# A change to a kernel

A Trainium2 kernel in Tile. Each change is traced through the code before it is run; then its result is given, and at the end why.

## The kernel

This version passes the check below. Parts that the changes do not touch are left out, as marked.

~~~python
from contextlib import ExitStack
import concourse.bass as bass
import concourse.tile as tile
from concourse import mybir
from concourse.masks import make_identity
from concourse._compat import with_exitstack
F32 = mybir.dt.float32
BF16 = mybir.dt.bfloat16
I32 = mybir.dt.int32
AF = mybir.ActivationFunctionType
ALU = mybir.AluOpType
AX = mybir.AxisListType
PSUM = bass.MemoryType.PSUM
DRAM = bass.MemoryType.DRAM
P = 128
D = 256
KC = D // P
E = 8
# ... lines 19 to 23 left out
H = 16
HD = 16
HS = 32
# ... lines 27 to 29 left out
DI = 512
NDC = DI // P
NS = 16
RK = 64
TAPS = 4
class Net:
    def __init__(self, ctx, tc, B, T):
        self.tc, self.nc = tc, tc.nc
        self.B, self.T = B, T
        self.N = B * T
        self.NT = T // P
        self.C = self.N // P
        self.K = self.N // E
        self.KT = self.K // P
        nc = self.nc
        cp = ctx.enter_context(tc.tile_pool(name="consts", bufs=1))
        self.cp = cp
        self.ident = cp.tile([P, P], F32, name="ident")
        make_identity(nc, self.ident)
        self.ones = cp.tile([P, P], F32, name="ones")
        nc.gpsimd.memset(self.ones, 1.0)
        self.eps5 = cp.tile([P, 1], F32, name="eps5")
        nc.gpsimd.memset(self.eps5, 1e-5)
        self.eps6 = cp.tile([P, 1], F32, name="eps6")
        nc.gpsimd.memset(self.eps6, 1e-6)
    def stats(self, pool, x, eps):
        nc, NT = self.nc, self.NT
        st = pool.tile([P, NT, 6], F32, name="ln_st")
        mv = pool.tile([P, NT, 2], F32, name="ln_mv")
        for c in range(NT):
            nc.vector.bn_stats(st[:, c, :], x[:, c, :])
        for c in range(NT):
            nc.vector.bn_aggr(mv[:, c, :], st[:, c, :])
        sd = pool.tile([P, NT], F32, name="ln_sd")
        nc.scalar.activation(sd, mv[:, :, 1], AF.Sqrt, bias=eps)
        rs = pool.tile([P, NT], F32, name="ln_rs")
        nc.vector.reciprocal(rs, sd)
        return mv, rs
    def normalise(self, pool, out, x, eps):
        mv, rs = self.stats(pool, x, eps)
        for c in range(self.NT):
            self.nc.vector.tensor_scalar(
                out[:, c, 0:D], x[:, c, :], mv[:, c, 0:1], rs[:, c : c + 1], ALU.subtract, ALU.mult
            )
    def transposed(self, ps, x, put, tag):
        nc = self.nc
        for c0 in range(0, self.NT, 2):
            pt = ps.tile([P, KC, 2 * P], F32, name=f"tr_{tag}", tag=tag)
            for k in range(KC):
                for c in range(2):
                    nc.tensor.transpose(
                        pt[:, k, c * P : (c + 1) * P], x[:, c0 + c, k * P : (k + 1) * P], self.ident
                    )
            put(c0 * P, 2 * P, pt)
class Moe:
    def __init__(self, ctx, net, Wr, br, W_up, b_up, W_down, b_down):
        self.net, nc = net, net.nc
        self.W_up, self.b_up, self.W_down, self.b_down = W_up, b_up, W_down, b_down
        cp = net.cp
        C = net.C
        self.wr = cp.tile([P, KC, E], F32, name="wr")
        nc.sync.dma_start(self.wr, Wr.rearrange("(k p) e -> p k e", p=P))
        self.br = cp.tile([P, E], F32, name="br")
        nc.sync.dma_start(self.br, br.partition_broadcast(P))
        self.before = cp.tile([P, P], F32, name="before")
        nc.gpsimd.memset(self.before, 1.0)
        nc.gpsimd.affine_select(
            self.before, self.before, [[1, P]], ALU.is_gt, 0.0, base=0, channel_multiplier=-1
        )
        ii = cp.tile([P, P], I32, name="ii")
        nc.gpsimd.iota(ii, [[1, P]], base=0, channel_multiplier=0)
        self.col = cp.tile([P, P], F32, name="col")
        nc.vector.tensor_copy(self.col, ii)
        ip = cp.tile([P, 1], I32, name="ip")
        nc.gpsimd.iota(ip, [[0, 1]], base=0, channel_multiplier=1)
        self.row = cp.tile([P, 1], F32, name="row")
        nc.vector.tensor_copy(self.row, ip)
        self.cont = cp.tile([P, E, C], F32, name="cont")
        nc.gpsimd.memset(self.cont, 1.0)
        nc.gpsimd.memset(self.cont[:, :, 0:1], 0.0)
    def front(self, pool, ps, x, b, rows, S, tag):
        for _ in self.steps_front(pool, ps, x, b, rows, S, tag):
            pass
    def steps_front(self, pool, ps, x, b, rows, S, tag, big=None):
        net, nc = self.net, self.net.nc
        NT, T = net.NT, net.T
        r = pool.tile([P, NT, ROW], F32, name="moe_r")
        net.normalise(pool, r, x, net.eps5)
        xT = (big or pool).tile([P, KC, T], F32, name="moe_xT", tag="big")
        yield
        for c0 in range(0, NT, 2):
            pt = ps.tile([P, KC, 2 * P], F32, name="tr_moe", tag=tag)
# ... lines 122 to 162 left out
    def choose(self, S, idx):
        net, nc, tc = self.net, self.net.nc, self.net.tc
        C, K, KT = net.C, net.K, net.KT
        with tc.tile_pool(name="ch", bufs=1) as pool, tc.tile_pool(
            name="ch2", bufs=2
        ) as two, tc.tile_pool(name="ch_ps", bufs=2, space=PSUM) as ps, tc.tile_pool(
            name="ch_acc", bufs=2, space=PSUM
        ) as psa:
            thr = pool.tile([P, E], I32, name="thr")
            nc.vector.memset(thr, 0)
            for bit in range(29, -1, -1):
# ... lines 174 to 183 left out
                keep = two.tile([P, E], I32, name="keep")
# ... lines 185 to 187 left out
            def counted(m, name):
                pw = ps.tile([P, E, C], F32, name=f"pw_{name}", tag="ps")
                nc.tensor.matmul(pw, self.before, m, start=True, stop=True)
                pt = ps.tile([P, E, C], F32, name=f"pt_{name}", tag="ps")
# ... lines 192 to 211 left out
            feq, _ = counted(eq, "eq")
# ... lines 213 to 218 left out
            at, _ = counted(sel, "sel")
# ... lines 220 to 262 left out
                two_parts = two.tile([P, 2 * KT], F32, name="parts")
# ... lines 264 to 268 left out
    def experts(self, rows, idx, acc):
        net, nc, tc = self.net, self.net.nc, self.net.tc
        K, KT = net.K, net.KT
        HALF = min(512, K)
        with tc.tile_pool(name="ex_w", bufs=2) as wp, tc.tile_pool(
            name="ex_t", bufs=2 * KT
        ) as tp, tc.tile_pool(name="ex_m", bufs=2) as mp, tc.tile_pool(
            name="ex_o", bufs=4
        ) as op, tc.tile_pool(name="ex_pt", bufs=2, space=PSUM) as pst, tc.tile_pool(
            name="ex_pm", bufs=3, space=PSUM
        ) as psm, tc.tile_pool(name="ex_po", bufs=3, space=PSUM) as pso:
            for e in range(E):
# ... lines 281 to 311 left out
                for j in range(0, KT, 2):
                    pt = pst.tile([P, KC, 2 * P], F32, name="pt")
# ... lines 314 to 321 left out
                for t0 in range(0, K, HALF):
                    for n, (f0, fw) in enumerate(FCH):
# ... lines 324 to 329 left out
                        nc.scalar.activation(
                            mid[0:fw, n, t0 : t0 + HALF], pm[0:fw, :], AF.Silu,
                            bias=bu[0:fw, n : n + 1],
                        )
                for j in range(KT):
                    po = pso.tile([P, D], F32, name="po")
# ... lines 336 to 350 left out
class Attention:
    W = 512
    def __init__(self, net, pool, w_qkv, w_out, b_out):
        self.net, nc = net, net.nc
        T, W = net.T, self.W
        self.wq = pool.tile([P, KC, H, HS], F32, name="wq")
        self.wk = pool.tile([P, KC, H, HS], F32, name="wk")
        for w, c0 in ((self.wq, 0), (self.wk, D)):
            nc.gpsimd.memset(w, 0.0)
            for k in range(KC):
                nc.sync.dma_start(
                    w[:, k, :, 0:HD],
                    w_qkv[k * P : (k + 1) * P, c0 : c0 + D].rearrange("p (h d) -> p h d", d=HD),
                )
        self.wv = pool.tile([P, KC, D], F32, name="wv")
        nc.sync.dma_start(self.wv, w_qkv[:, 2 * D : 3 * D].rearrange("(k p) d -> p k d", p=P))
        self.wo = pool.tile([P, KC, D], F32, name="wo")
        nc.sync.dma_start(self.wo, w_out.rearrange("(k p) d -> p k d", p=P))
        self.bo = pool.tile([1, D], F32, name="bo")
        nc.sync.dma_start(self.bo, b_out.unsqueeze(0))
        self.one_row = pool.tile([P, HG, HS], F32, name="one_row")
        nc.gpsimd.memset(self.one_row, 0.0)
        nc.gpsimd.memset(self.one_row[:, :, HD : HD + 1], 1.0)
        pk = net.cp.tile([P, 1], F32, name="one_col")
        nc.gpsimd.memset(pk, 0.0)
        self.one_col = pk
        self.mask = pool.tile([P, W], F32, name="mask")
        nc.gpsimd.memset(self.mask, 0.0)
        nc.gpsimd.affine_select(
            self.mask[:, W - P : W], self.mask[:, W - P : W], [[-1, P]], ALU.is_ge, MASK,
            base=0, channel_multiplier=1,
        )
        self.mx, self.va = [], []
        for i in range(2):
            m = pool.tile([P, net.NT, HG, HS], F32, name=f"mx{i}")
            nc.gpsimd.memset(m, 0.0)
            self.mx.append(m)
            v = pool.tile([P, net.NT, H, HS], F32, name=f"at_v{i}")
            nc.gpsimd.memset(v, 0.0)
            nc.gpsimd.memset(v[:, :, :, HD : HD + 1], 1.0)
            self.va.append(v)
        self.rows = [(i, k0, min((i + 1) * P, k0 + W)) for i in range(net.NT)
                     for k0 in range(0, (i + 1) * P, W)]
        self.cols = [(a, j) for a in range(0, T, W) for j in range((a + W) // P)]
    def ones_at_16(self, ps):
        nc = self.net.nc
        pt = ps.tile([P, P], F32, name="oc", tag="s")
        nc.tensor.transpose(pt, self.one_row.rearrange("p h s -> p (h s)"), self.net.ident)
        nc.vector.tensor_copy(self.one_col, pt[:, 0:1])
    def steps_in(self, q, pools, load):
        net, nc = self.net, self.net.nc
        q.x = pools["x"].tile([P, net.NT, D], F32, name="xt")
        load(q.x)
        xn = pools["big"].tile([P, net.NT, D], F32, name="at_xn", tag="big")
        net.normalise(pools["sm"], xn, q.x, net.eps5)
        q.xT = pools["xT"].tile([P, KC, net.T], F32, name="at_xT")
        yield
        for c0 in range(0, net.NT, 2):
            pt = pools["ps"].tile([P, KC, 2 * P], F32, name="tr", tag="s")
# ... lines 410 to 418 left out
        for c0 in range(0, net.NT, 2):
            pv = pools["ps"].tile([P, 2, D], F32, name="pv", tag="s")
# ... lines 421 to 430 left out
    def steps_qk(self, q, g, pools):
        net, nc = self.net, self.net.nc
        T, W = net.T, self.W
# ... lines 434 to 436 left out
        for t0 in range(0, T, W):
            for w, dst in ((self.wq, qT), (self.wk, kT)):
                pq = pools["ps"].tile([P, W], F32, name="pq", tag="s")
# ... lines 440 to 454 left out
            s = pools["ps"].tile([P, self.W], F32, name=name, tag="s")
# ... lines 456 to 458 left out
    def maxima(self, pools, unit, q, g, s):
        nc, W = self.net.nc, self.W
        i, k0, k1 = unit
        w, mx = k1 - k0, self.mx[g % 2]
        for h, sh in s.items():
# ... lines 464 to 466 left out
            else:
                junk = pools["junk"].tile([P, W], F32, name="junk")
                nc.vector.tensor_tensor_reduce(
                    junk[:, 0:w], sh[:, 0:w], self.mask[:, W - w : W], 1.0,
                    q.part[h] if k0 else -3e38, ALU.add, ALU.max, mx[:, i, h, HD : HD + 1],
                )
    def less_max(self, pools, q, g, a):
        net, nc, W = self.net, self.net.nc, self.W
        pm = pools["ps"].tile([P, W], F32, name="pm", tag="s")
        for n in range(W // P):
            nc.tensor.transpose(
                pm[:, n * P : (n + 1) * P],
                self.mx[g % 2][:, a // P + n, :, :].rearrange("p h s -> p (h s)"), net.ident,
# ... lines 480 to 482 left out
        nc.vector.scalar_tensor_tensor(
            q.qm[g][:, a : a + W], pm, -1.0, q.qk[g][0][:, a : a + W], ALU.mult, ALU.add
        )
    def weights(self, pools, unit, s, pT):
        nc, W = self.net.nc, self.W
        a, j = unit
        w = W - max(0, j * P - a)
        for h, sh in s.items():
            nc.scalar.activation(pT[:, h, 0:w], sh[:, 0:w], AF.Exp, scale=1.0 / HD**0.5)
# ... lines 492 to 498 left out
    def sums(self, pools, unit, q, g, pT):
        nc, W = self.net.nc, self.W
        a, j = unit
        if j == 0:
            q.po[g, a] = pools["po"].tile([P, W], F32, name="po")
        o = max(0, j * P - a)
        for h in range(HG):
            nc.tensor.matmul(
                q.po[g, a][h * HS : (h + 1) * HS, o:W], self.va[q.b % 2][:, j, g * HG + h, :],
                pT[:, h, 0 : W - o], start=(j == 0), stop=(j == (a + W) // P - 1),
            )
        if j == (a + W) // P - 1:
            q.so[g, a] = pools["so"].tile([P, W], F32, name="so")
            nc.scalar.copy(q.so[g, a], q.po.pop((g, a)))
    def divided(self, pools, q, g, a):
        net, nc, W = self.net, self.net.nc, self.W
        so, nt, i0 = q.so.pop((g, a)), W // P, a // P
        if g == 0 and a == 0:
            q.on = pools["on"].tile([P, net.NT, D], F32, name="at_on")
        pn = pools["ps"].tile([P, nt, HG, HS], F32, name="pn", tag="s")
        for i in range(nt):
            nc.tensor.transpose(
                pn[:, i, :, :].rearrange("p h s -> p (h s)"), so[:, i * P : (i + 1) * P],
                net.ident,
# ... lines 523 to 525 left out
        nc.vector.tensor_tensor(
# ... lines 527 to 529 left out
            pn[:, :, :, 0:HD], ri.to_broadcast([P, nt, HG, HD]), ALU.mult,
        )
    def steps_out(self, q, pools, store):
        net, nc = self.net, self.net.nc
        oT = pools["big"].tile([P, KC, net.T], F32, name="at_oT", tag="big")
        for c0 in range(0, net.NT, 2):
            pt = pools["ps"].tile([P, KC, 2 * P], F32, name="tro", tag="s")
            for k in range(KC):
                for c in range(2):
                    nc.tensor.transpose(
                        pt[:, k, c * P : (c + 1) * P], q.on[:, c0 + c, k * P : (k + 1) * P],
                        net.ident,
                    )
            nc.scalar.copy(oT[:, :, c0 * P : (c0 + 2) * P], pt)
            yield
        for c0 in range(0, net.NT, 2):
            po = pools["ps"].tile([P, 2, D], F32, name="pr", tag="s")
            for c in range(2):
                nc.tensor.matmul(po[:, c, :], net.ones[0:1, :], self.bo, start=True, stop=False)
                for k in range(KC):
                    nc.tensor.matmul(
                        po[:, c, :], oT[:, k, (c0 + c) * P : (c0 + c + 1) * P], self.wo[:, k, :],
                        start=False, stop=(k == KC - 1),
                    )
            nc.vector.tensor_tensor(
                q.x[:, c0 : c0 + 2, :], q.x[:, c0 : c0 + 2, :], po, ALU.add
            )
            yield
        yield from store(q.x, q.b)
    class Sequence:
        def __init__(self, b):
            self.b, self.qk, self.qm, self.po, self.so, self.part = b, {}, {}, {}, {}, {}
    def run(self, pools, load, store):
        net = self.net
        self.ones_at_16(pools["ps"])
        seqs = [self.Sequence(b) for b in range(net.B)]
        groups = [(q, g) for q in seqs for g in range(NG)]
        LAG, U = 2, len(self.rows)
        def drain(steps):
            for _ in steps:
                pass
        def take(steps, n):
            for _ in range(n):
                next(steps, None)
        first = self.steps_in(seqs[0], pools, lambda x: load(x, 0))
        drain(first)
        drain(self.steps_qk(seqs[0], 0, pools))
        behind = []
        ins = outs = iter(())
# ... lines 579 to 581 left out
        for t in range(len(groups) + 1):
# ... lines 583 to 585 left out
            if now and now[1] == 2 and now[0].b + 1 < net.B:
                ins = self.steps_in(
                    seqs[now[0].b + 1], pools, lambda x, b=now[0].b + 1: load(x, b)
                )
            if now and now[1] == NG - 1:
                drain(ins)
            qk = self.steps_qk(nxt[0], nxt[1], pools) if nxt else iter(())
            for u in range(U):
# ... lines 594 to 599 left out
                if old:
# ... lines 601 to 603 left out
                    def cols_of(r, a=a, j=j, q0=q0, okT=okT, oqm=oqm):
                        return okT[r, j * P : (j + 1) * P], oqm[r, q0 : a + self.W]
                    pT = pools["pT"].tile([P, HG, self.W], F32, name="pT")
# ... lines 607 to 613 left out
                if old:
                    self.causal(self.cols[u], pT)
                    behind.append((self.cols[u], old[0], old[1], pT))
                while len(behind) > LAG:
                    sums_of(behind.pop(0))
                if u == 1 and old:
                    self.less_max(pools, old[0], old[1], self.W)
                if u == 3 and t > 1:
                    self.divided(pools, *groups[t - 2], self.W)
                    if groups[t - 2][1] == NG - 1:
                        outs = self.steps_out(groups[t - 2][0], pools, store)
                if u == 5 and now:
                    self.less_max(pools, now[0], now[1], 0)
                if u == 7 and old:
                    self.divided(pools, old[0], old[1], 0)
                if u in (2, 4, 8, 10):
                    take(qk, 1)
                take(ins, 1)
                take(outs, 1)
        while behind:
            sums_of(behind.pop(0))
# ... lines 635 to 717 stand in the diff
        self.taps = pool.tile([P, NDC, TAPS], F32, name="taps")
# ... lines 719 to 846 stand in the diff
    tc: tile.TileContext,
    x: bass.AP,
    w_qkv: bass.AP,
    w_out: bass.AP,
    b_out: bass.AP,
    Wr: bass.AP,
    br: bass.AP,
    W_up: bass.AP,
    b_up: bass.AP,
    W_down: bass.AP,
    b_down: bass.AP,
    ln_gamma: bass.AP,
    ln_beta: bass.AP,
    in_proj_t: bass.AP,
    conv_w: bass.AP,
    conv_b: bass.AP,
    x_proj_t: bass.AP,
    dt_proj_t: bass.AP,
    dt_proj_b: bass.AP,
    A_log: bass.AP,
    Dp: bass.AP,
    out_proj_t: bass.AP,
    Wr_t: bass.AP,
    Wk_t: bass.AP,
    Wv_t: bass.AP,
    mu_r: bass.AP,
    mu_k: bass.AP,
    out: bass.AP,
):
    nc = tc.nc
    B, T, _ = x.shape
    net = Net(ctx, tc, B, T)
    N, NT = net.N, net.NT
# ... lines 880 to 882 left out
    dram1 = ctx.enter_context(tc.tile_pool(name="dram1", bufs=1, space=DRAM))
    dram2 = ctx.enter_context(tc.tile_pool(name="dram2", bufs=2, space=DRAM))
    acc = [dram1.tile([N, D], F32, name=f"acc{i}") for i in range(2)]
# ... lines 886 to 888 left out
    def pool_in(st, name, bufs, **kw):
        return st.enter_context(tc.tile_pool(name=name, bufs=bufs, **kw))
    xf, of_out = x.rearrange("b t d -> (b t) d"), out.rearrange("b t d -> (b t) d")
    with ExitStack() as st:
        at = Attention(net, pool_in(st, "at_w", 1), w_qkv, w_out, b_out)
        with ExitStack() as ph:
            pool = pool_in(ph, "f", 2)
            ps = pool_in(ph, "f_ps", 3, space=PSUM)
            for b in range(B):
                xt = pool.tile([P, NT, D], F32, name="xt")
                nc.sync.dma_start(xt, of(xf, b))
                moe.front(pool, ps, xt, b, rows[0], S, "mm")
                nc.sync.dma_start(of(acc[0], b), xt)
        moe.choose(S, idx)
        moe.experts(rows[0], idx, acc[0])
        with ExitStack() as ph:
            pools = {
                "x": pool_in(ph, "at_x", 2), "big": pool_in(ph, "at_big", 2),
                "xT": pool_in(ph, "at_xT", 2), "qk": pool_in(ph, "at_qk", 3),
                "qm": pool_in(ph, "at_qm", 2), "pT": pool_in(ph, "at_pT", 4),
                "so": pool_in(ph, "at_so", 2), "on": pool_in(ph, "at_on", 1),
                "sm": pool_in(ph, "at_sm", 2),
                "junk": pool_in(ph, "at_junk", 1),
                "ps": pool_in(ph, "at_ps", 7, space=PSUM),
                "po": pool_in(ph, "at_po", 1, space=PSUM),
            }
            front = pool_in(ph, "at_f", 1)
            def load(xt, b):
                nc.sync.dma_start(xt, of(acc[0], b))
            def store(xt, b):
                nc.sync.dma_start(of(acc[1], b), xt)
                yield from moe.steps_front(
                    front, pools["ps"], xt, b, rows[1], S, "s", pools["big"]
                )
# ... lines 923 to 950 stand in the diff
    "L1_attn_ln_beta", "L1_attn_in_proj_w", "L1_attn_conv_w", "L1_attn_conv_b",
    "L1_attn_x_proj_w", "L1_attn_dt_proj_w", "L1_attn_dt_proj_b", "L1_attn_A_log", "L1_attn_D",
    "L1_attn_out_proj_w", "L1_ffn_W_r", "L1_ffn_W_k", "L1_ffn_W_v", "L1_ffn_mu_r", "L1_ffn_mu_k",
]
_TRANSPOSED = {
    "L1_attn_in_proj_w", "L1_attn_x_proj_w", "L1_attn_dt_proj_w", "L1_attn_out_proj_w",
    "L1_ffn_W_r", "L1_ffn_W_k", "L1_ffn_W_v",
}
_OUTS = [((8, 1024, 256), "float32")]
def kernel(**inputs):
    import numpy as _np
    import concourse.bacc as _bacc
    import concourse.tile as _tile
    from concourse import mybir as _mybir
    from concourse.bass_utils import run_bass_kernel_spmd as _run
    nc = _bacc.Bacc("TRN2", target_bir_lowering=False, num_devices=1)
    arrays, args = {}, []
    for name in _INS:
        a = _np.asarray(inputs[name])
        a = _np.ascontiguousarray(a.T if name in _TRANSPOSED else a)
        arrays[f"in_{name}_dram"] = a
        args.append(nc.dram_tensor(f"in_{name}_dram", a.shape, _mybir.dt.from_np(a.dtype), kind="ExternalInput").ap())
    for i, (shape, dtype) in enumerate(_OUTS):
        dt = _mybir.dt.from_np(_np.dtype(dtype))
        args.append(nc.dram_tensor(f"out_{i}_dram", shape, dt, kind="ExternalOutput").ap())
# ... lines 976 to 980 left out
~~~

## The check

Each version is built for the chip and then run in the instruction-level simulator with its race detector on. The run must end, and the outputs must be finite and agree with the reference within bounds. A version can fail by a data race, a semaphore race, a deadlock, NaN or inf, wrong values, a read of memory that it has not written, or a refusal by the build. The simulator fills memory that was never written with NaN and refuses most reads of bytes that still belong to an earlier tile. Tile gives a tile its slot at its first write; tiles of one tag take their slots in the order in which the code first writes them, while other ready work may be reordered; a deadlock over slots is found when the kernel is built.

## Change 1, to the kernel above

~~~diff
--- before.py
+++ after.py
@@ -635,83 +635,33 @@
         self.divided(pools, *groups[-1], self.W)
         drain(outs)
         drain(self.steps_out(groups[-1][0], pools, store))
-class ChannelMix:
-    def __init__(self, net, pool, Wr_t, Wk_t, Wv_t, mu_r, mu_k):
-        self.net, nc = net, net.nc
-        self.w = []
-        for n, w in (("cm_wr", Wr_t), ("cm_wk", Wk_t), ("cm_wv", Wv_t)):
-            t = pool.tile([P, KC, D], F32, name=n)
-            nc.sync.dma_start(t, w.rearrange("(k p) d -> p k d", p=P))
-            self.w.append(t)
-        self.mu = []
-        for n, m in (("cm_mr", mu_r), ("cm_mk", mu_k)):
-            t = pool.tile([P, KC], F32, name=n)
-            nc.sync.dma_start(t, m.rearrange("(k p) -> p k", p=P))
-            self.mu.append(t)
-    def sequence(self, pools, x):
-        net, nc = self.net, self.net.nc
-        T = net.T
-        HALF = min(512, T)
-        wr, wk, wv = self.w
-        mr, mk = self.mu
-        pool, small, ps = pools
-        xn = pool.tile([P, net.NT, D], F32, name="tok")
-        net.normalise(small, xn, x, net.eps5)
-        xT = pool.tile([P, KC, 1 + T], F32, name="feat")
-        nc.gpsimd.memset(xT[:, :, 0:1], 0.0)
-        net.transposed(
-            ps, xn, lambda t0, w, p: nc.scalar.copy(xT[:, :, 1 + t0 : 1 + t0 + w], p), "mm"
-        )
-        for t0 in range(0, T, HALF):
-            prev = xT[:, :, t0 : t0 + HALF]
-            xk = pool.tile([P, KC, HALF], F32, name="xk")
-            nc.vector.tensor_tensor(xk, xT[:, :, t0 + 1 : t0 + 1 + HALF], prev, ALU.subtract)
-            xr = pool.tile([P, KC, HALF], F32, name="xr")
-            for dst, m in ((xr, mr), (xk, mk)):
-                for k in range(KC):
-                    nc.vector.scalar_tensor_tensor(
-                        dst[:, k, :], xk[:, k, :], m[:, k : k + 1], prev[:, k, :],
-                        ALU.mult, ALU.add,
-                    )
-            ka = pool.tile([P, KC, HALF], F32, name="ka")
-            for m in range(KC):
-                pk = ps.tile([P, HALF], F32, name="pk", tag="mm")
-                for k in range(KC):
-                    nc.tensor.matmul(
-                        pk, wk[:, k, m * P : (m + 1) * P], xk[:, k, :],
-                        start=(k == 0), stop=(k == KC - 1),
-                    )
-                nc.scalar.activation(ka[:, m, :], pk, AF.Relu)
-                nc.vector.tensor_tensor(ka[:, m, :], ka[:, m, :], ka[:, m, :], ALU.mult)
-            for i in range(0, HALF, P):
-                c = (t0 + i) // P
-                pr = ps.tile([P, D], F32, name="pr", tag="mm")
-                for k in range(KC):
-                    nc.tensor.matmul(
-                        pr, xr[:, k, i : i + P], wr[:, k, :], start=(k == 0), stop=(k == KC - 1)
-                    )
-                r = small.tile([P, D], F32, name="cm_r")
-                nc.scalar.activation(r, pr, AF.Sigmoid)
-                pv = ps.tile([P, D], F32, name="pv", tag="mm")
-                for k in range(KC):
-                    nc.tensor.matmul(
-                        pv, ka[:, k, i : i + P], wv[:, k, :], start=(k == 0), stop=(k == KC - 1)
-                    )
-                t = small.tile([P, D], F32, name="cm_t")
-                nc.vector.scalar_tensor_tensor(t, pv, 0.5, r, ALU.mult, ALU.mult)
-                nc.gpsimd.tensor_tensor(x[:, c, :], x[:, c, :], t, ALU.add)
-class Mamba:
-    def __init__(self, net, pool, ln_gamma, ln_beta, in_t, conv_w, conv_b, xp_t, dtp_t, dtp_b,
-                 A_log, Dp, out_t):
+class Layer1:
+    W = 512
+    SLOTS = 5
+    def __init__(self, net, pool, Wr_t, Wk_t, Wv_t, mu_r, mu_k, ln_gamma, ln_beta, in_t, conv_w,
+                 conv_b, xp_t, dtp_t, dtp_b, A_log, Dp, out_t):
         self.net, nc = net, net.nc
         def column(name, ap, n):
             t = pool.tile([P, n], F32, name=name)
             nc.sync.dma_start(t, ap.rearrange("(c p) -> p c", p=P))
             return t
+        self.mixed = {}
+        for n, w, mu in (("r", Wr_t, mu_r), ("k", Wk_t, mu_k)):
+            m = column(f"cm_m{n}", mu, KC)
+            w0 = pool.tile([P, KC, D], F32, name=f"cm_w{n}0")
+            nc.sync.dma_start(w0, w.rearrange("(k p) d -> p k d", p=P))
+            w1 = pool.tile([P, KC, D], F32, name=f"cm_w{n}1")
+            n1 = pool.tile([P, KC], F32, name=f"cm_n{n}")
+            nc.vector.tensor_scalar(n1, m, -1.0, 1.0, ALU.mult, ALU.add)
+            for k in range(KC):
+                nc.vector.tensor_scalar(w1[:, k, :], w0[:, k, :], n1[:, k : k + 1], None, ALU.mult)
+                nc.vector.tensor_scalar(w0[:, k, :], w0[:, k, :], m[:, k : k + 1], None, ALU.mult)
+            self.mixed[n] = (w1, w0)
+        self.wv = pool.tile([P, KC, D], F32, name="cm_wv")
+        nc.sync.dma_start(self.wv, Wv_t.rearrange("(k p) d -> p k d", p=P))
         self.gamma = column("ln_g", ln_gamma, KC)
         self.beta = column("ln_b", ln_beta, KC)
         self.conv_b = column("conv_b", conv_b, NDC)
-        self.dt_b = column("dt_b", dtp_b, NDC)
         self.skip = column("skip", Dp, NDC)
         self.w_in = pool.tile([P, KC, 2 * DI], F32, name="w_in")
         nc.sync.dma_start(self.w_in, in_t.rearrange("(k p) e -> p k e", p=P))
@@ -719,128 +669,360 @@
         nc.sync.dma_start(self.taps, conv_w.rearrange("(c p) o k -> p c (o k)", p=P))
         self.w_x = pool.tile([P, NDC, RK + 2 * NS], F32, name="w_x")
         nc.sync.dma_start(self.w_x, xp_t.rearrange("(c p) e -> p c e", p=P))
-        self.w_dt = pool.tile([RK, DI], F32, name="w_dt")
-        nc.sync.dma_start(self.w_dt, dtp_t)
+        self.w_dt = pool.tile([RK + 1, DI], F32, name="w_dt")
+        nc.sync.dma_start(self.w_dt[0:RK, :], dtp_t)
+        nc.sync.dma_start(self.w_dt[RK : RK + 1, :], dtp_b.unsqueeze(0))
         self.w_out = pool.tile([P, NDC, D], F32, name="w_out")
         nc.sync.dma_start(self.w_out, out_t.rearrange("(c p) e -> p c e", p=P))
         self.A = pool.tile([P, NDC, NS], F32, name="A")
         nc.sync.dma_start(self.A, A_log.rearrange("(c p) n -> p c n", p=P))
         nc.scalar.activation(self.A, self.A, AF.Exp)
         nc.vector.tensor_scalar(self.A, self.A, -1.0, None, ALU.mult)
-    def softplus(self, small, out, v, b):
+    def tables(self):
+        self.net.nc.scalar.preload_act_table_set("natural_log_exp_and_others")
+    def rsqrt(self, small, v, name):
         nc = self.net.nc
-        w = v.shape[-1]
-        e = small.tile([P, w], F32, name="sp_e")
-        nc.scalar.activation(e, v, AF.Abs, bias=b)
-        nc.scalar.activation(e, e, AF.Exp, scale=-1.0)
-        e1 = small.tile([P, w], F32, name="sp_e1")
-        nc.vector.tensor_scalar(e1, e, 1.0, None, ALU.add)
-        l = small.tile([P, w], F32, name="sp_l")
-        nc.scalar.activation(l, e1, AF.Ln)
-        nc.vector.scalar_tensor_tensor(e1, e1, -1.0, e, ALU.add, ALU.subtract)
-        nc.vector.tensor_tensor(l, l, e1, ALU.subtract)
-        nc.vector.tensor_scalar(out, v, b, 0.0, ALU.add, ALU.max)
-        nc.vector.tensor_tensor(out, out, l, ALU.add)
-    def sequence(self, pools, x):
+        s = list(v.shape)
+        r = small.tile(s, F32, name=f"{name}_r")
+        nc.scalar.activation(r, v, AF.Ln)
+        nc.scalar.activation(r, r, AF.Exp, scale=-0.5)
+        t = small.tile(s, F32, name=f"{name}_t")
+        nc.vector.tensor_tensor(t, r, r, ALU.mult)
+        nc.vector.tensor_tensor(t, t, v, ALU.mult)
+        nc.vector.tensor_scalar(t, t, -0.5, 1.5, ALU.mult, ALU.add)
+        nc.vector.tensor_tensor(r, r, t, ALU.mult)
+        return r
+    def stats(self, small, x, keep):
+        nc, NT = self.net.nc, self.net.NT
+        st = small.tile([P, NT, 6], F32, name="ln_st")
+        mv = small.tile([P, NT, 2], F32, name="ln_mv")
+        for c0 in range(0, NT, 4):
+            for c in range(c0, c0 + 4):
+                nc.vector.bn_stats(st[:, c, :], x[:, c, :])
+            for c in range(c0, c0 + 4):
+                nc.vector.bn_aggr(mv[:, c, :], st[:, c, :])
+            yield
+        keep.append(mv)
+    def turned(self, pools, x, scale, offset, put):
         net, nc = self.net, self.net.nc
-        NT, T = net.NT, net.T
-        HALF = min(512, T)
-        pool, dpool, small, bp, sc, ps, psy, dram = pools
-        halves = [slice(t0, t0 + HALF) for t0 in range(0, T, HALF)]
-        xn = pool.tile([P, NT, D], F32, name="xn", tag="tok")
-        net.normalise(small, xn, x, net.eps5)
-        nc.gpsimd.tensor_tensor(x, x, xn, ALU.add)
-        net.normalise(small, xn, xn, net.eps6)
-        hT = pool.tile([P, KC, 1 + T], F32, name="hT", tag="feat")
+        for c0 in range(0, net.NT, 2):
+            xn = pools["xn"].tile([P, 2, D], F32, name="xn")
+            for c in range(2):
+                nc.scalar.activation(
+                    xn[:, c, :], x[:, c0 + c, :], AF.Identity,
+                    bias=offset[:, c0 + c : c0 + c + 1], scale=scale[:, c0 + c : c0 + c + 1],
+                )
+            pt = pools["ps"].tile([P, KC, 2 * P], F32, name="tr", tag="mm")
+            for k in range(KC):
+                for c in range(2):
+                    nc.tensor.transpose(
+                        pt[:, k, c * P : (c + 1) * P], xn[:, c, k * P : (k + 1) * P], net.ident
+                    )
+            put(c0 * P, 2 * P, pt)
+            yield
+    def steps_mix(self, pools, x):
+        net, nc = self.net, self.net.nc
+        T, W, NT = net.T, self.W, net.NT
+        small, ps = pools["small"], pools["ps"]
+        keep = []
+        yield from self.stats(small, x, keep)
+        mv, = keep
+        ve = small.tile([P, NT], F32, name="cm_ve")
+        nc.vector.tensor_scalar(ve, mv[:, :, 1], 1e-5, None, ALU.add)
+        rs = self.rsqrt(small, ve, "cm")
+        off = small.tile([P, NT], F32, name="cm_off")
+        nc.vector.scalar_tensor_tensor(off, mv[:, :, 0], -1.0, rs, ALU.mult, ALU.mult)
+        xT = pools["mixT"].tile([P, KC, 1 + T], F32, name="mixT")
+        nc.gpsimd.memset(xT[:, :, 0:1], 0.0)
+        yield
+        yield from self.turned(
+            pools, x, rs, off,
+            lambda t0, w, p: nc.scalar.copy(xT[:, :, 1 + t0 : 1 + t0 + w], p),
+        )
+        for t0 in range(0, T, W):
+            ka = pools["ka"].tile([P, KC, W], F32, name="ka", tag="ka")
+            for m in range(KC):
+                pk = ps.tile([P, W], F32, name="pk", tag="mm")
+                for k in range(KC):
+                    for late, w in enumerate(self.mixed["k"]):
+                        nc.tensor.matmul(
+                            pk, w[:, k, m * P : (m + 1) * P],
+                            xT[:, k, t0 + late : t0 + late + W],
+                            start=(k + late == 0), stop=(k + late == KC),
+                        )
+                nc.scalar.activation(ka[:, m, :], pk, AF.Relu)
+                nc.scalar.activation(ka[:, m, :], ka[:, m, :], AF.Square)
+                yield
+            for i in range(0, W, 2 * P):
+                c = (t0 + i) // P
+                pr = ps.tile([P, 2, D], F32, name="pr", tag="mm")
+                for j in range(2):
+                    for k in range(KC):
+                        for late, w in enumerate(self.mixed["r"]):
+                            s = t0 + i + j * P + late
+                            nc.tensor.matmul(
+                                pr[:, j, :], xT[:, k, s : s + P], w[:, k, :],
+                                start=(k + late == 0), stop=(k + late == KC),
+                            )
+                r = pools["r"].tile([P, 2, D], F32, name="cm_r")
+                nc.scalar.activation(r, pr, AF.Sigmoid)
+                self.tables()
+                pv = ps.tile([P, 2, D], F32, name="pv", tag="mm")
+                for j in range(2):
+                    for k in range(KC):
+                        nc.tensor.matmul(
+                            pv[:, j, :], ka[:, k, i + j * P : i + (j + 1) * P], self.wv[:, k, :],
+                            start=(k == 0), stop=(k == KC - 1),
+                        )
+                nc.vector.scalar_tensor_tensor(r, pv, 0.5, r, ALU.mult, ALU.mult)
+                nc.gpsimd.tensor_tensor(x[:, c : c + 2, :], x[:, c : c + 2, :], r, ALU.add)
+                yield
+    def steps_before(self, q, pools, load):
+        net, nc = self.net, self.net.nc
+        T, W, NT = net.T, self.W, net.NT
+        small, ps = pools["small"], pools["ps"]
+        q.x = pools["x"].tile([P, NT, D], F32, name="xt")
+        load(q.x)
+        yield
+        yield from self.steps_mix(pools, q.x)
+        keep = []
+        yield from self.stats(small, q.x, keep)
+        mv, = keep
+        ve = small.tile([P, NT], F32, name="n_ve")
+        nc.vector.tensor_scalar(ve, mv[:, :, 1], 1e-5, None, ALU.add)
+        r = self.rsqrt(small, ve, "n")
+        v2 = small.tile([P, NT], F32, name="n_v2")
+        nc.vector.tensor_tensor(v2, r, r, ALU.mult)
+        nc.vector.tensor_tensor(v2, v2, mv[:, :, 1], ALU.mult)
+        nc.vector.tensor_scalar(v2, v2, 1e-6, None, ALU.add)
+        r2 = self.rsqrt(small, v2, "n2")
+        nc.vector.tensor_tensor(r2, r2, r, ALU.mult)
+        off = small.tile([P, NT], F32, name="n_off")
+        nc.vector.scalar_tensor_tensor(off, mv[:, :, 0], -1.0, r, ALU.mult, ALU.mult)
+        off2 = small.tile([P, NT], F32, name="n_off2")
+        nc.vector.scalar_tensor_tensor(off2, mv[:, :, 0], -1.0, r2, ALU.mult, ALU.mult)
+        up = small.tile([P, NT], F32, name="n_up")
+        nc.vector.tensor_scalar(up, r, 1.0, None, ALU.add)
+        q.hT = pools["hT"].tile([P, KC, T], F32, name="hT")
+        yield
         def put(t0, w, p):
             for k in range(KC):
                 nc.scalar.activation(
-                    hT[:, k, t0 : t0 + w], p[:, k, :], AF.Identity,
+                    q.hT[:, k, t0 : t0 + w], p[:, k, :], AF.Identity,
                     bias=self.beta[:, k : k + 1], scale=self.gamma[:, k : k + 1],
                 )
-        net.transposed(ps, xn, put, "mm")
-        def in_proj(e0, t):
-            pu = ps.tile([P, HALF], F32, name="pu", tag="mm")
-            for k in range(KC):
-                nc.tensor.matmul(
-                    pu, self.w_in[:, k, e0 : e0 + P], hT[:, k, t],
-                    start=(k == 0), stop=(k == KC - 1),
-                )
-            return pu
-        uc, zs, delta, du = [], [], [], []
+        yield from self.turned(pools, q.x, r2, off2, put)
+        for c0 in range(0, NT, 4):
+            for c in range(c0, c0 + 4):
+                nc.gpsimd.tensor_scalar(
+                    q.x[:, c, :], q.x[:, c, :], up[:, c : c + 1], off[:, c : c + 1],
+                    ALU.mult, ALU.add,
+                )
+            yield
+        q.uc = []
         for c in range(NDC):
-            u = small.tile([P, TAPS - 1 + T], F32, name="u")
+            u = pools["u"].tile([P, TAPS - 1 + T], F32, name="u")
             nc.gpsimd.memset(u[:, 0 : TAPS - 1], 0.0)
-            z = dpool.tile([P, T], F32, name="zs")
-            zs.append(z)
-            for t in halves:
-                pu = in_proj(c * P, t)
-                nc.scalar.copy(u[:, TAPS - 1 + t.start : TAPS - 1 + t.stop], pu)
-            for t in halves:
-                pz = in_proj(DI + c * P, t)
-                nc.scalar.activation(z[:, t], pz, AF.Silu)
-            o = dpool.tile([P, T], F32, name="uc")
-            uc.append(o)
+            for t0 in range(0, T, W):
+                nc.scalar.copy(
+                    u[:, TAPS - 1 + t0 : TAPS - 1 + t0 + W], self.in_proj(q, ps, c * P, t0)
+                )
+                yield
+            o = pools["uc"].tile([P, T], F32, name="uc")
             w = self.taps[:, c, :]
-            nc.vector.tensor_scalar(o, u[:, 0:T], w[:, 0:1], None, ALU.mult)
+            nc.scalar.mul(o, u[:, 0:T], w[:, 0:1])
             for k in range(1, TAPS):
-                nc.vector.scalar_tensor_tensor(
-                    o, u[:, k : k + T], w[:, k : k + 1], o, ALU.mult, ALU.add
-                )
+                yield
+                tap = pools["ka"].tile([P, T], F32, name="tap", tag="ka")
+                nc.scalar.mul(tap, u[:, k : k + T], w[:, k : k + 1])
+                nc.gpsimd.tensor_tensor(o, o, tap, ALU.add)
             nc.scalar.activation(o, o, AF.Silu, bias=self.conv_b[:, c : c + 1])
-        xd = pool.tile([RK + 2 * NS, T], F32, name="xd")
-        for t in halves:
-            px = ps.tile([RK + 2 * NS, HALF], F32, name="px", tag="mm")
+            self.tables()
+            q.uc.append(o)
+            yield
+    def steps_low(self, q, pools):
+        net, nc = self.net, self.net.nc
+        T, W, ps = net.T, self.W, pools["ps"]
+        q.xd = pools["xd"].tile([RK + 1, T], F32, name="xd")
+        nc.gpsimd.memset(q.xd[RK : RK + 1, :], 1.0)
+        q.bc = pools["dram"].tile([2, NS, T], F32, name="bc")
+        for t0 in range(0, T, W):
+            px = ps.tile([RK + 2 * NS, W], F32, name="px", tag="mm")
             for c in range(NDC):
                 nc.tensor.matmul(
-                    px, self.w_x[:, c, :], uc[c][:, t], start=(c == 0), stop=(c == NDC - 1)
-                )
-            nc.scalar.copy(xd[:, t], px)
-        bc = dram.tile([2, NS, T], F32, name="bc")
-        nc.sync.dma_start(bc.rearrange("a n t -> (a n) t"), xd[RK : RK + 2 * NS, :])
-        for c in range(NDC):
-            dl = dpool.tile([P, T], F32, name="delta")
-            delta.append(dl)
-            for t in halves:
-                pd = ps.tile([P, HALF], F32, name="pd", tag="mm")
+                    px, self.w_x[:, c, :], q.uc[c][:, t0 : t0 + W],
+                    start=(c == 0), stop=(c == NDC - 1),
+                )
+            nc.scalar.copy(q.xd[0:RK, t0 : t0 + W], px[0:RK, :])
+            bch = pools["bch"].tile([RK + 2 * NS, W], F32, name="bch")
+            nc.scalar.copy(bch[RK : RK + 2 * NS, :], px[RK : RK + 2 * NS, :])
+            nc.sync.dma_start(
+                q.bc[:, :, t0 : t0 + W].rearrange("a n t -> (a n) t"), bch[RK : RK + 2 * NS, :]
+            )
+            yield
+        q.sent = True
+        yield from self.steps_delta(q, 0, pools)
+    def in_proj(self, q, ps, e0, t0):
+        pu = ps.tile([P, self.W], F32, name="pu", tag="mm")
+        for k in range(KC):
+            self.net.nc.tensor.matmul(
+                pu, self.w_in[:, k, e0 : e0 + P], q.hT[:, k, t0 : t0 + self.W],
+                start=(k == 0), stop=(k == KC - 1),
+            )
+        return pu
+    def steps_delta(self, q, c, pools):
+        net, nc = self.net, self.net.nc
+        T, W = net.T, self.W
+        dl = pools["delta"].tile([P, T], F32, name="delta")
+        e = du = pools["du"].tile([P, T], F32, name="du")
+        for t0 in range(0, T, W):
+            pd = pools["ps"].tile([P, W], F32, name="pd", tag="mm")
+            nc.tensor.matmul(
+                pd, self.w_dt[:, c * P : (c + 1) * P], q.xd[:, t0 : t0 + W], start=True, stop=True
+            )
+            nc.scalar.copy(dl[:, t0 : t0 + W], pd)
+            nc.scalar.activation(e[:, t0 : t0 + W], pd, AF.Abs)
+            yield
+        nc.scalar.activation(e, e, AF.Exp, scale=-1.0)
+        e1 = pools["sp1"].tile([P, T], F32, name="sp_e1")
+        nc.scalar.activation(e1, e, AF.Identity, bias=net.ones[:, 0:1])
+        nc.vector.scalar_tensor_tensor(e, e1, -1.0, e, ALU.add, ALU.subtract)
+        nc.scalar.activation(e1, e1, AF.Ln)
+        yield
+        nc.gpsimd.tensor_tensor(e1, e1, e, ALU.subtract)
+        yield
+        nc.vector.scalar_tensor_tensor(dl, dl, 0.0, e1, ALU.max, ALU.add)
+        nc.gpsimd.tensor_tensor(du, dl, q.uc[c], ALU.mult)
+        q.delta[c], q.du[c] = dl, du
+        yield
+    def steps_gate(self, q, c, pools):
+        nc = self.net.nc
+        z = pools["zs"].tile([P, self.net.T], F32, name="zs")
+        for t0 in range(0, self.net.T, self.W):
+            pz = self.in_proj(q, pools["ps"], DI + c * P, t0)
+            nc.scalar.activation(z[:, t0 : t0 + self.W], pz, AF.Silu)
+            self.tables()
+            if t0 + self.W >= self.net.T:
+                q.zs = z
+            yield
+    def steps_behind(self, q, pools, store):
+        net, nc = self.net, self.net.nc
+        for c0 in range(0, net.NT, 2):
+            po = pools["ps"].tile([P, 2, D], F32, name="pp", tag="mm")
+            for j in range(2):
+                for c in range(NDC):
+                    nc.tensor.matmul(
+                        po[:, j, :], q.uc[c][:, (c0 + j) * P : (c0 + j + 1) * P],
+                        self.w_out[:, c, :], start=(c == 0), stop=(c == NDC - 1),
+                    )
+            nc.vector.tensor_tensor(
+                q.x[:, c0 : c0 + 2, :], q.x[:, c0 : c0 + 2, :], po, ALU.add
+            )
+            yield
+        yield from self.steps_mix(pools, q.x)
+        store(q.x)
+        yield
+    class Sequence:
+        def __init__(self, b):
+            self.b, self.delta, self.du, self.sent = b, {}, {}, False
+    def run(self, pools, load, store):
+        net, nc = self.net, self.net.nc
+        T, W = net.T, self.W
+        seqs = [self.Sequence(b) for b in range(net.B)]
+        order = [
+            (b, c, n) for b in range(net.B) for c in range(NDC)
+            for n in (range(NS) if c % 2 == 0 else range(NS - 1, -1, -1))
+        ]
+        uses = {}
+        for i, (b, c, n) in enumerate(order):
+            uses.setdefault((b, n), []).append(i)
+        held = {}
+        def next_use(key, i):
+            return min((j for j in uses[key] if j > i), default=len(order))
+        def fetch(i, ready):
+            for j in range(i + 1, len(order)):
+                b, c, n = order[j]
+                if any(k == (b, n) for k, _ in held.values()):
+                    continue
+                if b not in ready:
+                    return False
+                free = [s for s in range(self.SLOTS) if s not in held]
+                if free:
+                    s = free[0]
+                else:
+                    s = max(held, key=lambda s: next_use(held[s][0], i))
+                    if next_use(held[s][0], i) <= j:
+                        return False
+                t = pools["bc"].tile([P, 2, T], F32, name=f"bc{s}")
+                nc.sync.dma_start(t, seqs[b].bc[:, n, :].partition_broadcast(P))
+                held[s] = ((b, n), t)
+                return True
+            return False
+        def drain(steps):
+            for _ in steps:
+                pass
+        self.tables()
+        drain(self.steps_before(seqs[0], pools, lambda x: load(x, 0)))
+        drain(self.steps_low(seqs[0], pools))
+        ready = {0}
+        while fetch(-1, ready):
+            pass
+        side = iter(())
+        for i, (b, c, n) in enumerate(order):
+            q = seqs[b]
+            k = i % NS
+            if k == 0:
+                if c == NDC - 1 and b + 1 < net.B:
+                    drain(side)
+                    side = self.steps_low(seqs[b + 1], pools)
+                if c == 0:
+                    parts = []
+                    if b > 0:
+                        parts.append(self.steps_behind(
+                            seqs[b - 1], pools, lambda x, b=b - 1: store(x, b)
+                        ))
+                    if b + 1 < net.B:
+                        parts.append(self.steps_before(
+                            seqs[b + 1], pools, lambda x, b=b + 1: load(x, b)
+                        ))
+                    side = (None for p in parts for _ in p)
+                gate = self.steps_gate(q, c, pools)
+                more = self.steps_delta(q, c + 1, pools) if c + 1 < NDC else iter(())
+                py = pools["y"].tile([P, T], F32, name="y")
+            bc = next(t for key, t in held.values() if key == (b, n))
+            h = pools["h"].tile([P, T], F32, name="h")
+            nc.scalar.activation(h, q.delta[c], AF.Exp, scale=self.A[:, c, n : n + 1])
+            dbu = pools["dbu"].tile([P, T], F32, name="dbu")
+            nc.gpsimd.tensor_tensor(dbu, q.du[c], bc[:, 0, :], ALU.mult)
+            nc.vector.tensor_tensor_scan(h, h, dbu, 0.0, ALU.mult, ALU.add)
+            hc = pools["hc"].tile([P, T], F32, name="hc")
+            nc.vector.tensor_tensor(hc, h, bc[:, 1, :], ALU.mult)
+            for t0 in range(0, T, W):
                 nc.tensor.matmul(
-                    pd, self.w_dt[:, c * P : (c + 1) * P], xd[0:RK, t], start=True, stop=True
-                )
-                self.softplus(small, dl[:, t], pd, self.dt_b[:, c : c + 1])
-            d = dpool.tile([P, T], F32, name="du")
-            du.append(d)
-            nc.gpsimd.tensor_tensor(d, dl, uc[c], ALU.mult)
-        for c0 in range(0, NDC, 2):
-            two = range(c0, c0 + 2)
-            py = {c: psy.tile([P, T], F32, name=f"y{c - c0}") for c in two}
-            for n in range(NS):
-                b = bp.tile([P, 2, T], F32, name="b")
-                nc.sync.dma_start(b, bc[:, n, :].partition_broadcast(P))
-                for c in two:
-                    dA = sc.tile([P, T], F32, name="dA")
-                    nc.scalar.activation(dA, delta[c], AF.Exp, scale=self.A[:, c, n : n + 1])
-                    dbu = sc.tile([P, T], F32, name="dbu")
-                    nc.gpsimd.tensor_tensor(dbu, du[c], b[:, 0, :], ALU.mult)
-                    h = sc.tile([P, T], F32, name="h")
-                    nc.vector.tensor_tensor_scan(h, dA, dbu, 0.0, ALU.mult, ALU.add)
-                    nc.vector.tensor_tensor(h, h, b[:, 1, :], ALU.mult)
-                    for t in halves:
-                        nc.tensor.matmul(
-                            py[c][:, t], net.ident, h[:, t], start=(n == 0), stop=(n == NS - 1)
-                        )
-            for c in two:
+                    py[:, t0 : t0 + W], net.ident, hc[:, t0 : t0 + W],
+                    start=(k == 0), stop=(k == NS - 1),
+                )
+            fetch(i, ready)
+            for _ in range(2 if k % 2 else 1):
+                next(side, None)
+            if k in (2, 3):
+                next(gate, None)
+            if k in (4, 6, 8, 10, 12):
+                next(more, None)
+            if k == NS - 1:
                 nc.vector.scalar_tensor_tensor(
-                    uc[c], uc[c], self.skip[:, c : c + 1], py[c], ALU.mult, ALU.add
-                )
-                nc.gpsimd.tensor_tensor(uc[c], uc[c], zs[c], ALU.mult)
-        for i in range(NT):
-            po = ps.tile([P, D], F32, name="pp", tag="mm")
-            for c in range(NDC):
-                nc.tensor.matmul(
-                    po, uc[c][:, i * P : (i + 1) * P], self.w_out[:, c, :],
-                    start=(c == 0), stop=(c == NDC - 1),
-                )
-            nc.vector.tensor_tensor(x[:, i, :], x[:, i, :], po, ALU.add)
+                    q.uc[c], q.uc[c], self.skip[:, c : c + 1], py, ALU.mult, ALU.add
+                )
+                nc.gpsimd.tensor_tensor(q.uc[c], q.uc[c], q.zs, ALU.mult)
+                if c == NDC - 1:
+                    drain(side)
+                    if b + 1 < net.B:
+                        ready.add(b + 1)
+                        while fetch(i, ready):
+                            pass
+            elif b + 1 < net.B and seqs[b + 1].sent:
+                ready.add(b + 1)
+        drain(self.steps_behind(seqs[-1], pools, lambda x: store(x, net.B - 1)))
 @with_exitstack
 def kernel_body(
     ctx: ExitStack,
@@ -923,28 +1105,28 @@
             at.run(pools, load, store)
     with ExitStack() as st:
         w = pool_in(st, "l1_w", 1)
-        mix = ChannelMix(net, w, Wr_t, Wk_t, Wv_t, mu_r, mu_k)
-        ssm = Mamba(
-            net, w, ln_gamma, ln_beta, in_proj_t, conv_w, conv_b, x_proj_t, dt_proj_t, dt_proj_b,
-            A_log, Dp, out_proj_t,
+        layer1 = Layer1(
+            net, w, Wr_t, Wk_t, Wv_t, mu_r, mu_k, ln_gamma, ln_beta, in_proj_t, conv_w, conv_b,
+            x_proj_t, dt_proj_t, dt_proj_b, A_log, Dp, out_proj_t,
         )
         moe.choose(S, idx)
         moe.experts(rows[1], idx, acc[1])
-        pool, small = pool_in(st, "l1_a", 1), pool_in(st, "l1_sm", 2)
-        ps = pool_in(st, "l1_ps", 4, space=PSUM)
-        mix_pools = (pool, small, ps)
-        ssm_pools = (
-            pool, pool_in(st, "l1_d", NDC), small, pool_in(st, "l1_b", 2), pool_in(st, "l1_s", 2),
-            ps, pool_in(st, "l1_y", 1, space=PSUM), dram2,
-        )
-        io = pool_in(st, "l1_io", 2)
-        for b in range(B):
-            xt = io.tile([P, NT, D], F32, name="xt")
+        pools = {
+            name: pool_in(st, f"l1_{name}", bufs) for name, bufs in (
+                ("x", 2), ("mixT", 1), ("ka", 1), ("r", 2), ("hT", 2), ("u", 1), ("uc", 2 * NDC),
+                ("xd", 1), ("bch", 1), ("delta", 2), ("du", 2), ("sp1", 1), ("zs", 1),
+                ("bc", 1), ("dbu", 2), ("hc", 2), ("xn", 1), ("small", 2),
+            )
+        }
+        pools["dram"] = dram2
+        pools["ps"] = pool_in(st, "l1_ps", 2, space=PSUM)
+        pools["y"] = pool_in(st, "l1_y", 1, space=PSUM)
+        pools["h"] = pool_in(st, "l1_h", 2, space=PSUM)
+        def load(xt, b):
             nc.sync.dma_start(xt, of(acc[1], b))
-            mix.sequence(mix_pools, xt)
-            ssm.sequence(ssm_pools, xt)
-            mix.sequence(mix_pools, xt)
+        def store(xt, b):
             nc.sync.dma_start(of(of_out, b), xt)
+        layer1.run(pools, load, store)
 _INS = [
     "L0_attn_x", "L0_attn_w_qkv", "L0_attn_w_out", "L0_attn_b_out", "L0_ffn_Wr", "L0_ffn_br",
     "L0_ffn_W_up", "L0_ffn_b_up", "L0_ffn_W_down", "L0_ffn_b_down", "L1_attn_ln_gamma",
~~~

### Trace

1. Hunks in order.
 - `ChannelMix`/`Mamba` become `Layer1`; the mix weights are split into `w1`, `w0` per `r` and `k`.
 - `w_dt` grows to `[RK + 1, DI]` with `dtp_b` in row 64; `dt_b` goes.
 - `rsqrt`, `stats`, `turned`, `steps_mix`, `steps_before`, `steps_low`, `steps_delta`, `steps_gate` and `steps_behind` are new generators. PSUM tag `mm` and the SBUF tags `ka`, `xn`, `u`, `uc`, `xd`, `bch`, `delta`, `du`, `sp1`, `zs` are touched.
 - `run` interleaves them around the scan with tags `h` (PSUM), `dbu`, `hc`, `y` and five `bc{s}` tags.
 - `kernel_body` opens the new pools.

2. Space. T=1024, NT=8, W=512, C=64. PSUM: `ps` 2 banks, `y` 4 KiB = 2 banks, `h` 2×2 banks, which is 8 of 8. SBUF per partition, with small tiles padded to 32 bytes:
 - `l1_w`: 8192+2048+8192+1536+2048+4096+256+64+256 = 26688.
 - Pools: x 16384, mixT 8224, ka 4096, r 4096, hT 16384, u 4128, uc 32768, xd 4096, bch 2048, delta 8192, du 8192, sp1 4096, zs 4096, bc 40960, dbu 8192, hc 8192, xn 2048, small 1344. The sum is 177536.
 - Printed constants: 2560+2048+64+192 = 4864.

 The total is 209088 of about 212992, leaving 3904. `S` and `idx` are set in lines left out. A `[P, E, C]` fp32 tile would take 2048 and would fit, but its size is not printed. This stays open as a narrow margin.

3. Mix algebra. The old form is prev + m(cur − prev) = (1−m)prev + m·cur. `self.mixed[n] = (w1, w0)` gives late=0 the factor 1−m at columns `t0`, which is prev, and late=1 the factor m at `t0+1`. `w1` is formed before `w0` is scaled in place. Start occurs only at k=0, late=0; stop (`k + late == KC`) only at k=1, late=1. The halves of `pr` and `pv` share a bank, but the first group finishes before the second starts. The Trainium skill's PSUM page says a new first matmul clears bits and not data, so the finished half survives.

4. Double normalisation. xn = (x−μ)r has variance r²v, so `v2 = r*r*v + 1e-6` and `r2 = rsqrt(v2)*r` are right. `off2 = -μ r2` fits. Then x + xn = x(1+r) − μr, which is `up` and `off`. The update of `q.x` follows `turned`, which reads the old value. The Ln/Exp rsqrt gets a Newton step, r(1.5 − 0.5 v r²), so table error shrinks. Correct.

5. Softplus. `pd` includes the bias through `xd` row 64, set by `memset(q.xd[RK : RK + 1, :], 1.0)`; K=65 on both operands. e=exp(−|v|), e1=1+e, the correction is (e1−1)−e, and the result is max(v,0)+ln e1−correction. This equals the removed code. `e` is computed into the `du` tile; its last reader is the GpSimd subtraction before `du` is overwritten. Every byte of `xd` is written before use. `bch` rows 64..95 are written and only those are sent.

6. Could scan operands be illegal? `h` is fp32 PSUM, written by ScalarE, scanned in place by VectorE with `dbu` in SBUF. `hc` reads `h` and SBUF `bc`: one PSUM input each. GpSimd touches only `du`, `bc`, `dbu`, `uc`, `zs`, `q.x`, `tap`, `e1`, `dl`, all SBUF. `nc.scalar.mul(o, u, w[:, 0:1])` takes a column where a constant is the common form; the engine's scale accepts a `[128,1]` pointer, so hardware allows it. Whether the method and `preload_act_table_set` accept these arguments is not settled by printed lines.

7. Prefetch by hand. Before step 0, n=0..4 are held; for j=5 the farthest next use is 4, so it stops. Step 0: n=0 is next used at 31 > 5, so n=5 replaces it. Step 10 fetches 15, and 11..15 are held. Step 11: the next missing is j=21 (n=10), farthest next use is 20, so False. Step 16 uses n=15, next at 47 > 21, so n=10 is fetched five steps ahead. Step 58 fetches n=0 for step 63. Step 59 wants (1,0): if sequence 1 has sent, dead tiles are evicted (next use 512). Otherwise the end of step 63 drains `side`, adds 1 and fetches five. The `next(...)` lookup always finds its tile. An evicted tile may be used again only through a new fetch, so no old reader is traced after the new write.

8. Is `bc` in DRAM read early? `q.sent = True` stands after both column halves are written, and `ready` follows `sent` or a full drain. Sequence b+2 is written at (b+1, c=3), after the last fetch for b was traced. Closed.

9. Slot cycles: does a tile's last access precede, in code order, the write of the tile taking its slot?
 - `mm`: every tile is consumed before its generator yields; `pr` is read by Sigmoid before `pv` is written.
 - `zs`, 1 slot: written at k=2 and 3; the previous gate multiply was at k=15. `q.zs` is set on the second `next`, at k=3.
 - `delta`, `du`, 2 slots: c+1 is made at k=4..12 of c, when c−1 is done. For (b+1, 0) it runs at c=3, when c=2 is done.
 - `sp1`: `more` is empty at c=3, where `steps_low` runs its delta; never two at once.
 - `xd`, 1 slot: the last reader for b is delta 3, made during c=2; the next write is at c=3.
 - `y`, 1 slot: read at k=15 before the next k=0.
 - `uc`, 8 slots; `x`, `hT`, 2 each: `steps_behind(b-1)` is fully consumed before `steps_before(b+1)` because `parts` is chained. `hT` of b−1 ended with its gates.
 - `ka`, 1 slot, shared with `tap`: both occur in one sequential stream, each consumed before the next.

 No cycle appears.

10. `more` needs five `next` calls: two halves, Exp/Ln, subtract, final. k in (4, 6, 8, 10, 12) gives five, so `q.delta[c+1]` exists at the next c. `steps_low` has 7 steps against 24 `next` calls. The last sequence's `side` drains before the final `steps_behind`. `uc[c]` is gated only after delta and `px` have read it.

11. Weighing. No fault is found in order, initialisation or arithmetic. The riskiest access is the recycled `bc{s}` slot, closed by `if next_use(held[s][0], i) <= j: return False`. What remains is a refusal by the build, over the 3904 bytes left for unseen constants or the two ScalarE calls. The forecast is a pass.

Verdict before the run: it passes the check (chance of passing: 77 in 100).

### Result

The version passed the check.

## Why change 1 passed

A near version was refused by the build:

~~~text
ValueError: I-23427: Engine Pool is invalid for TensorScalarPtr instruction. Must be DVE. A scalar_tensor_tensor runs only on the Vector engine (DVE), and the compiler refuses the program. Use nc.vector.scalar_tensor_tensor
  line 1122, in kernel_body: layer1.run(pools, load, store)
  line 962, in run: drain(self.steps_before(seqs[0], pools, lambda x: load(x, 0)))
  line 959, in drain: for _ in steps:
  line 836, in steps_before: nc.gpsimd.scalar_tensor_tensor(
~~~

From that version to this one (the hunks that bear on the fault; 8 others are left out):

~~~diff
--- before.py
+++ after.py
@@ -741,5 +741,5 @@
         )
         for t0 in range(0, T, W):
-            ka = pools["ka"].tile([P, KC, W], F32, name="ka")
+            ka = pools["ka"].tile([P, KC, W], F32, name="ka", tag="ka")
             for m in range(KC):
                 pk = ps.tile([P, W], F32, name="pk", tag="mm")
@@ -831,14 +831,17 @@
             o = pools["uc"].tile([P, T], F32, name="uc")
             w = self.taps[:, c, :]
-            nc.gpsimd.tensor_scalar(o, u[:, 0:T], w[:, 0:1], None, ALU.mult)
+            nc.scalar.mul(o, u[:, 0:T], w[:, 0:1])
             for k in range(1, TAPS):
                 yield
-                nc.gpsimd.scalar_tensor_tensor(
-                    o, u[:, k : k + T], w[:, k : k + 1], o, ALU.mult, ALU.add
-                )
+                tap = pools["ka"].tile([P, T], F32, name="tap", tag="ka")
+                nc.scalar.mul(tap, u[:, k : k + T], w[:, k : k + 1])
+                nc.gpsimd.tensor_tensor(o, o, tap, ALU.add)
             nc.scalar.activation(o, o, AF.Silu, bias=self.conv_b[:, c : c + 1])
             self.tables()
             q.uc.append(o)
             yield
+    def steps_low(self, q, pools):
+        net, nc = self.net, self.net.nc
+        T, W, ps = net.T, self.W, pools["ps"]
         q.xd = pools["xd"].tile([RK + 1, T], F32, name="xd")
         nc.gpsimd.memset(q.xd[RK : RK + 1, :], 1.0)
@@ -883,5 +887,5 @@
         e1 = pools["sp1"].tile([P, T], F32, name="sp_e1")
         nc.scalar.activation(e1, e, AF.Identity, bias=net.ones[:, 0:1])
-        nc.gpsimd.scalar_tensor_tensor(e, e1, -1.0, e, ALU.add, ALU.subtract)
+        nc.vector.scalar_tensor_tensor(e, e1, -1.0, e, ALU.add, ALU.subtract)
         nc.scalar.activation(e1, e1, AF.Ln)
         yield
~~~

The place closest to a refusal is the convolution in `steps_before`. Each tap after the first is an in-place multiply-add on `o`, and the new scheme keeps that add off VectorE. The near version wrote it as `nc.gpsimd.scalar_tensor_tensor(`, and its message names that call in `steps_before`: "Engine Pool is invalid for TensorScalarPtr instruction. Must be DVE."

The passing version splits it in two. `nc.scalar.mul(tap, u[:, k : k + T], w[:, k : k + 1])` forms the product. `nc.gpsimd.tensor_tensor(o, o, tap, ALU.add)` then adds two SBUF tiles, a form Pool accepts. The correction in `steps_delta` had the same Pool call and now reads `nc.vector.scalar_tensor_tensor(e, e1, -1.0, e, ALU.add, ALU.subtract)`. The build stopped at the first call, so the second site's refusal was not run.

The deciding rule comes from the message. The kernel before the change issued its convolution taps after the first through `nc.vector.scalar_tensor_tensor(`, which kept it legal.

`tap` needs no extra memory, because it shares the one slot of tag `ka` with a tile of equal size, 4096 bytes per partition, inside one sequential stream.

On a chip. No chip run of this version is shown, and a pass in the simulator leaves that open.

The trace in hindsight. The forecast was right. Steps 7 to 9 carry it: prefetch, DRAM order and slot order hold on recount, and step 2's 209088 and 3904 recount the same. Step 1 is false in counting `rsqrt` among the generators: it has no `yield` and returns `r`. Step 6 is false in "GpSimd touches only": GpSimd also reads `r`, `up` and `off` and memsets `xT`, `u` and `q.xd`, all still in SBUF. Step 6 tested Pool's operands for memory but never whether Pool may run each opcode, which is where the near version failed. The pass settles the doubts of steps 2 and 6: the unseen `S` and `idx` fit, and the builder takes `nc.scalar.mul` with a column and `preload_act_table_set`. Step 2 rested on left-out lines.

To carry over. When elementwise work is moved from VectorE to GpSimd, check that the opcode itself is allowed there, besides the operands' memory: by this message `scalar_tensor_tensor` is refused on Pool, while the passing build accepts `tensor_tensor` and `tensor_scalar` there.
